# Attention loop: where the scalar engine evacuates the finished group's P·V sums, and at which step the tensor engine switches to weighting values mid-step

A Trainium2 kernel in raw Bass, reviewed for correctness before it was run.

## The reference

~~~python
import numpy as np
import jax
import jax.numpy as jnp
def _softmax(x, axis=-1):
    return jax.nn.softmax(x, axis=axis)
def _gelu(x):
    return jax.nn.gelu(x, approximate=True)
def _silu(x):
    return jax.nn.silu(x)
def _sigmoid(x):
    return jax.nn.sigmoid(x)
def _layernorm(x, axis=-1, eps=1e-05):
    m = jnp.mean(x, axis=axis, keepdims=True)
    v = jnp.var(x, axis=axis, keepdims=True)
    return (x - m) / jnp.sqrt(v + eps)
def _scatter_add(tgt, idx, src, axis=0):
    return tgt.at[idx].add(src)
def _segment_sum(src, seg, n):
    return jax.ops.segment_sum(src, seg, n)
kernel_name = 'mk_lm_tower_d1_tok_ids1024_r4_1a863f'
def setup_inputs(seed: int=0):
    np.random.seed(seed)
    _w = jnp.asarray
    def _rec_inputs():
        import jax
        import jax.numpy as jnp
        _rk = jax.random.key(seed)
        x = jax.random.randint(jax.random.fold_in(_rk, 1), (4, 512), 0, 256, jnp.int32)
        return x
    x = _rec_inputs()
    def _L0_tok_setup():
        import jax, jax.numpy as jnp
        import numpy as np
        B, T, V = (8, 512, 256)
        key = jax.random.key(seed)
        k1, k2, k3, k4, k5 = jax.random.split(key, 5)
        idx = jax.random.randint(k1, (B, T), 0, V)
        v = 0.02 * jax.random.normal(k2, (T, 1), dtype=jnp.float32)
        Wk = 0.02 * jax.random.normal(k3, (V, V), dtype=jnp.float32)
        Wq = 0.02 * jax.random.normal(k4, (V, V), dtype=jnp.float32)
        Wv = 0.02 * jax.random.normal(k5, (V, V), dtype=jnp.float32)
        return {'idx': idx, 'v': v, 'Wk': Wk, 'Wq': Wq, 'Wv': Wv}
    _L0_tok_all = _L0_tok_setup()
    _L0_tok_in = {k: v for k, v in _L0_tok_all.items() if k in ('v', 'Wk', 'Wq', 'Wv')}
    del _L0_tok_all
    def _L0_attn_setup():
        import jax, jax.numpy as jnp
        import numpy as np
        EMBED = 256
        HEADS = 16
        HEAD_DIM = EMBED // HEADS
        key = jax.random.key(seed)
        k1, k2, k3, k4, k5 = jax.random.split(key, 5)
        scale = 1.0 / np.sqrt(EMBED)
        return {'x': jax.random.normal(k1, (4, 512, EMBED), dtype=jnp.float32), 'qkv_w': jax.random.uniform(k2, (3 * EMBED, EMBED), minval=-scale, maxval=scale, dtype=jnp.float32), 'qkv_b': jax.random.uniform(k3, (3 * EMBED,), minval=-scale, maxval=scale, dtype=jnp.float32), 'out_w': jax.random.uniform(k4, (EMBED, EMBED), minval=-scale, maxval=scale, dtype=jnp.float32), 'out_b': jax.random.uniform(k5, (EMBED,), minval=-scale, maxval=scale, dtype=jnp.float32)}
    _L0_attn_all = _L0_attn_setup()
    _L0_attn_in = {k: v for k, v in _L0_attn_all.items() if k in ('qkv_w', 'qkv_b', 'out_w', 'out_b')}
    del _L0_attn_all
    def _L0_ffn_setup():
        import jax, jax.numpy as jnp
        import numpy as np
        LORA_DIM = 16
        LORA_TOKEN_INDEX = 1
        B, S, D, H = (4, 512, 256, 1024)
        key = jax.random.key(seed)
        ks = jax.random.split(key, 6)
        x = jax.random.normal(ks[0], (B, S, D), dtype=jnp.float32)
        W1 = jax.random.normal(ks[1], (H, D), dtype=jnp.float32) * 0.02
        b1 = jnp.zeros((H,), dtype=jnp.float32)
        W2 = jax.random.normal(ks[2], (D, H), dtype=jnp.float32) * 0.02
        b2 = jnp.zeros((D,), dtype=jnp.float32)
        scale = jnp.asarray(0.001, dtype=jnp.float32)
        return {'x': x, 'W1': W1, 'b1': b1, 'W2': W2, 'b2': b2, 'scale': scale}
    _L0_ffn_all = _L0_ffn_setup()
    _L0_ffn_in = {k: v for k, v in _L0_ffn_all.items() if k in ('W1', 'b1', 'W2', 'b2', 'scale')}
    del _L0_ffn_all
    return {'x': x, 'L0_tok_v': _L0_tok_in['v'], 'L0_tok_Wk': _L0_tok_in['Wk'], 'L0_tok_Wq': _L0_tok_in['Wq'], 'L0_tok_Wv': _L0_tok_in['Wv'], 'L0_attn_qkv_w': _L0_attn_in['qkv_w'], 'L0_attn_qkv_b': _L0_attn_in['qkv_b'], 'L0_attn_out_w': _L0_attn_in['out_w'], 'L0_attn_out_b': _L0_attn_in['out_b'], 'L0_ffn_W1': _L0_ffn_in['W1'], 'L0_ffn_b1': _L0_ffn_in['b1'], 'L0_ffn_W2': _L0_ffn_in['W2'], 'L0_ffn_b2': _L0_ffn_in['b2'], 'L0_ffn_scale': _L0_ffn_in['scale']}
def reference(x, L0_tok_v, L0_tok_Wk, L0_tok_Wq, L0_tok_Wv, L0_attn_qkv_w, L0_attn_qkv_b, L0_attn_out_w, L0_attn_out_b, L0_ffn_W1, L0_ffn_b1, L0_ffn_W2, L0_ffn_b2, L0_ffn_scale):
    import jax
    import jax.numpy as jnp
    def _L0_tok_ref(idx, v, Wk, Wq, Wv):
        import jax, jax.numpy as jnp
        import numpy as np
        B, T, V = (8, 512, 256)
        Tn = v.shape[0]
        Vn = Wk.shape[0]
        e = jax.nn.one_hot(idx, Vn, dtype=jnp.float32)
        pos = jnp.arange(Tn)
        rel = jnp.clip(pos[:, None] - pos[None, :], 0)
        pos_embd = jnp.tril(v[rel, 0])
        layer_one = jnp.einsum('ts,bsv->btv', pos_embd, e)
        K = layer_one @ Wk.T
        Q = e @ Wq.T
        attention = jnp.einsum('btv,bsv->bts', Q, K)
        causal = jnp.tril(jnp.ones((Tn, Tn), dtype=bool))
        masked_attention = jnp.where(causal, attention, 0.0)
        output = jnp.einsum('bts,bsv->btv', masked_attention, e @ Wv.T)
        logits = output + 0.001
        return logits
    def _L0_attn_ref(x, qkv_w, qkv_b, out_w, out_b):
        import jax, jax.numpy as jnp
        import numpy as np
        EMBED = 256
        HEADS = 16
        HEAD_DIM = EMBED // HEADS
        b, n, _ = x.shape
        qkv = (jnp.einsum('bne,fe->bnf', x, qkv_w) + qkv_b).reshape(b, n, 3, HEADS, HEAD_DIM)
        q, k, v = (qkv[:, :, 0], qkv[:, :, 1], qkv[:, :, 2])
        scores = jnp.einsum('bnhd,bmhd->bhnm', q, k) / jnp.sqrt(jnp.float32(HEAD_DIM))
        attn = jax.nn.softmax(scores, axis=-1)
        out = jnp.einsum('bhnm,bmhd->bnhd', attn, v).reshape(b, n, EMBED)
        return jnp.einsum('bne,fe->bnf', out, out_w) + out_b
    def _L0_ffn_ref(x, W1, b1, W2, b2, scale):
        import jax, jax.numpy as jnp
        import numpy as np
        LORA_DIM = 16
        LORA_TOKEN_INDEX = 1
        B, S, D, H = (4, 512, 256, 1024)
        Bx, Sx, Dx = x.shape
        Hx = W1.shape[0]
        lt = jax.lax.dynamic_slice_in_dim(x, LORA_TOKEN_INDEX, LORA_DIM, axis=1)
        even = lt[:, ::2, :]
        odd = lt[:, 1::2, :]
        m1 = (even[:, :4, :, None] * odd[:, :4, None, :]).reshape(Bx, Hx, Dx)
        m2 = (even[:, 4:, :, None] * odd[:, 4:, None, :]).reshape(Bx, Dx, Hx)
        h = jnp.einsum('bsd,hd->bsh', x, W1) + scale * jnp.einsum('bsd,bhd->bsh', x, m1) + b1
        h = jax.nn.gelu(h, approximate=False)
        out = jnp.einsum('bsh,oh->bso', h, W2) + scale * jnp.einsum('bsh,boh->bso', h, m2) + b2
        return out
    h = _L0_tok_ref(x, L0_tok_v, L0_tok_Wk, L0_tok_Wq, L0_tok_Wv)
    h = h + _L0_attn_ref(_layernorm(h, axis=-1), L0_attn_qkv_w, L0_attn_qkv_b, L0_attn_out_w, L0_attn_out_b)
    h = h + _L0_ffn_ref(_layernorm(h, axis=-1), L0_ffn_W1, L0_ffn_b1, L0_ffn_W2, L0_ffn_b2, L0_ffn_scale)
    return h
_drawn_inputs = setup_inputs
def setup_inputs(seed=0):
    import zlib
    import numpy as np
    out = dict(_drawn_inputs(seed))
    spreads = {'L0_ffn_b1': (0.0, 0.1), 'L0_ffn_b2': (0.0, 0.1)}
    factors = {}
    for name, (base, spread) in spreads.items():
        noise = np.random.default_rng([zlib.crc32(name.encode()), seed]).standard_normal(out[name].shape)
        drawn = base * np.exp(spread * noise) if base else spread * noise
        out[name] = jnp.asarray(drawn.astype(out[name].dtype))
    for name, factor in factors.items():
        out[name] = (out[name] * factor).astype(out[name].dtype)
    return out
~~~

## The kernel before

This version passed the check below.

Parts that the change does not touch are left out, as marked.

~~~python
from contextlib import ExitStack
from itertools import islice
import numpy as np
import concourse.bass as bass
from concourse import mybir
F32 = mybir.dt.float32
F32R = mybir.dt.float32r
I32 = mybir.dt.int32
ALU = mybir.AluOpType
ACT = mybir.ActivationFunctionType
AX = mybir.AxisListType
P = 128
B, T = 4, 512
D = 256
HID = 1024
HEADS, HD = 16, 16
NT = T // P
ND = D // P
NH = HID // P
GH = 4
NG = HEADS // GH
GR = GH * HD
VW = 32
MAXROW = 96
STK = MAXROW + 2
SLOTS = 3
LEAD = 24
EARLY = 3
WIDE = 44
GELUS = 4
EPS = 1e-5
PROBS = 3
RING = 2
def tower_kernel(nc, A):
    ctx = ExitStack()
    with ctx:
        def sb(name, shape, dt=F32):
            return ctx.enter_context(nc.sbuf_tensor(name, shape, dt))
        def sem(name):
            return ctx.enter_context(nc.semaphore(name))
# ... lines 41 to 105 left out
        def pb(name, shape):
            return ctx.enter_context(nc.psum_tensor(name, shape, F32))
        bank = [pb(f"bank{n}", [P, T])[:, :] for n in range(8)]
        QG, EV, MIX = (0, 1, 2, 3), (0, 1, 2, 3), (0, 1)
        ATT_FIRST, TOK_FIRST = (2, 3, 0, 1), (2, 3, 0, 1)
        ATT, TOK = (4, 4, 4, 4), (7, 5, 6, 4)
        TOK_ORDER = (2, 3, 0, 1)
        TURN, QK, V = ((2, 3), (4, 5), (2, 3)), (4, 5, 2, 3), (2, 3)
        ODD, SUM, UP = 4, (0, 1, 6, 7), (2, 3, 4, 5)
# ... lines 115 to 127 left out
        S = {n: sem(n) for n in (
# ... lines 129 to 145 left out
        COUNT = dict(
# ... lines 147 to 157 left out
        SPLITS = [(toep, 0, T, 0), (wvT, T, ND * D, 0), (wqkvT, 1024, ND * 3 * D, 1), (woT, 2560, ND * D, 1)]
# ... lines 159 to 232 left out
                    first_stacks(seq_waits(sp, b, 1))
                for i in range(NT):
                    wait("out_made", i + 1)
                    sp.dma_start(A["out"][b, P * i:P * (i + 1), :], h[:, i, :]).then_inc(h_free, 16)
            with sp.Fori(0, B - 1) as b:
                sequence(b, True)
            sequence(B - 1, False)
            sp.wait_ge(h_free, 64 * B + 1)
        @block.gpsimd
        def _(pool):
            pool.memset(ident_made, 0.0).then_inc(consts, 1)
            pool.memset(causal[:, :], 1.0).then_inc(consts, 1)
            pool.memset(minus_half[:, :], -0.5).then_inc(consts, 1)
            pool.iota(iota_free[:, :], [[1, D]], base=0, channel_multiplier=0,
                      allow_small_or_imprecise_dtypes=True).then_inc(consts, 1)
            pool.iota(row_id[:, :], [[P, ND]], base=0, channel_multiplier=1,
                      allow_small_or_imprecise_dtypes=True).then_inc(consts, 1)
            pool.wait_ge(consts, 5)
            pool.affine_select(out=ident_made, in_=ident_made, compare_op=ALU.not_equal, fill=1.0,
                               base=0, pattern=[[-1, P]], channel_multiplier=1).then_inc(consts, 1)
            pool.affine_select(out=causal[:, :], in_=causal[:, :], compare_op=ALU.is_ge, fill=0.0,
                               base=0, pattern=[[1, P]], channel_multiplier=-1).then_inc(consts, 1)
            pool.wait_ge(consts, 6)
            pool.tensor_scalar(one_r[:, :], ident_made, 1.0, 0.0, ALU.mult, ALU.add).then_inc(consts, 1)
            for n, (dst, at, width, load) in enumerate(SPLITS):
                pool.wait_ge(w_loaded[load], 32)
                pool.tensor_scalar(flat(dst[0]), wstage[:, at:at + width], 1.0, 0.0, ALU.mult, ALU.add)\
                    .then_inc(split_h, 1)
            pool.memset(v_ext[:, :, :, HD:VW], 0.0).then_inc(v_set, 1)
            pool.wait_ge(v_set, 1)
            pool.memset(v_ext[:, :, :, HD:HD + 1], 1.0).then_inc(v_set, 1)
            pool.memset(f32(q_stack[0:MAXROW, :, :]), 0.0).then_inc(stacks_set, 1)
            pool.memset(f32(k_stack[0:STK, :, :]), 1.0).then_inc(stacks_set, 1)
            pool.wait_ge(small_loaded, 16 * 6)
            def inverse_std(wait, norm, part, first, last):
                wait(f"{norm}_eps", part + 1)
                pool.tensor_tensor(rstd[:, first:last], var_eps[:, first:last], minus_half[:, first:last], ALU.pow)\
                    .then_inc(S[f"{norm}_rstd"], 1)
            inverse_std(seq_waits(pool, 0), "tok", 0, 0, NT)
            def sequence(b, more):
                wait = seq_waits(pool, b)
                pool.wait_ge(h_free, b * 64 + 1)
                for i in range(NT):
                    wait("tok_made", i + 1)
                    pool.tensor_tensor(h[:, i, :], tok[:, i, :], out_bias[:, :], ALU.add)\
                        .then_inc(S["bias_added"], 1)
                inverse_std(wait, "h", 0, 0, 1)
                inverse_std(wait, "h", 1, 1, NT)
                for i in range(4):
                    wait("w1_h", i + 1)
                    cols = slice(D * i, D * (i + 1))
                    pool.tensor_tensor(w1_now[1][:, :, cols], w1_full[:, :, cols], f32(w1_now[0][:, :, cols]),
                                       ALU.subtract).then_inc(S["w1_l"], 1)
                if more:
                    inverse_std(seq_waits(pool, b, 1), "tok", 0, 0, NT)
                wait("h_normed", 1)
                wait("rest_normed", NT - 1)
                for i in range(NT):
                    pool.tensor_tensor(h[:, i, :], h[:, i, :], b2_row[:, :], ALU.add)\
                        .then_inc(S["b2_added"], 1)
            with pool.Fori(0, B - 1) as b:
                sequence(b, True)
            sequence(B - 1, False)
        @block.scalar
        def _(act):
            for j in range(ND):
                act.wait_ge(g_made, j + 1)
                act.activation(g_mat[0][:, j, :], bank[j][:, 0:D], ACT.Copy).then_inc(g_split_h, 1)
            def tok_operands(wait):
                for j in range(ND):
                    for part in range(2):
                        wait("qg_sum", 2 * j + part + 1)
                        act.activation(qgT[part][:, j, :], bank[QG[2 * j + part]], ACT.Copy).then_inc(S["qg_made"], 1)
                for i in range(NT):
                    wait("ev_sum", i + 1)
                    act.activation(ev[:, i, :, :], bank[EV[i]], ACT.Copy).then_inc(S["ev_made"], 1)
            def mix_high(wait, j):
                wait("mix_sum", j + 1)
                act.activation(mixT[0][:, j, :], bank[MIX[j]], ACT.Copy).then_inc(S["mix_h"], 1)
            def tok_out(wait, n, i, banks):
                wait("tok_sum", n + 1)
                act.activation(tok[:, i, :], bank[banks[i]][:, 0:D], ACT.Copy, bias=0.001)\
                    .then_inc(S["tok_made"], 1)
            def turned_high(wait, n, j):
                wait("turned", ND * n + j + 1)
                act.activation(xT[0][:, j, :], bank[TURN[n][j]], ACT.Copy).then_inc(S["xT_h"], 1)
            def qk_high(wait, n):
                f = (2, 0, 3, 1)[n]
                wait("qk_sum", n + 1)
                act.activation(qk[0][:, f, :], bank[QK[n]], ACT.Identity, bias=qk_bias[:, f:f + 1])\
                    .then_inc(S["qk_h"], 1)
            first = seq_waits(act, 0)
            tok_operands(first)
            for j in range(ND):
                mix_high(first, j)
            for i in range(NT):
                tok_out(first, i, i, TOK_FIRST)
            for j in range(ND):
                turned_high(first, 0, j)
            act.wait_ge(small_loaded, 16 * 6)
            for n in range(4):
                qk_high(first, n)
            def sequence(b, more):
                wait, wait_next = seq_waits(act, b), seq_waits(act, b, 1)
                def max_high(g):
                    wait("max_turned", g + 1)
                    act.activation(neg_max[0][:, g % 2, :], bank[7][0:GH * NT, 0:P], ACT.Copy, scale=-1.0)\
                        .then_inc(S["max_h"], 1)
                if more:
                    tok_operands(wait_next)
                max_high(0)
                if more:
                    for j in range(ND):
                        mix_high(wait_next, j)
                for s in range(NG * NT):
                    g, kb = s // NT, s % NT
                    for i in range(GH):
                        n = GH * s + i
                        wait("scoresT", n + 1)
                        if s >= PROBS and i == 0:
                            wait("pv_done", s - PROBS + 1)
                        act.activation(probs_ring[:, s % PROBS, i, :], bank[scoresT_bank(n)], ACT.Exp,
                                       scale=float(HD) ** -0.5).then_inc(S["exped"], 1)
                        if i == 1 and kb == 2 and g + 1 < NG:
                            max_high(g + 1)
                        if i == 1 and kb == 1 and g >= 1:
                            wait("pv_done", NT * g)
                            act.activation(attT[:, :], bank[6], ACT.Copy).then_inc(S["attT_made"], 1)
                turned_high(wait, 1, 0)
                wait("pv_done", NT * NG)
                act.activation(attT[:, :], bank[6], ACT.Copy).then_inc(S["attT_made"], 1)
                act.activation(table_switch[:, 0:1], minus_half[:, 0:1], ACT.Gelu)
                turned_high(wait, 1, 1)
                if more:
                    wait("bias_added", NT)
                    for n, i in enumerate(TOK_ORDER):
                        tok_out(wait_next, n, i, TOK)
                wait("h_normed", 1)
                act.activation(rows[0], xn[:, 0, :], ACT.Copy).then_inc(S["rows_h"], 1)
                wait("h_rstd", 2)
                wait("h_shift", 1)
                for i in range(1, NT):
                    act.activation(xn[:, i, :], h[:, i, :], ACT.Identity, scale=rstd[:, i:i + 1],
                                   bias=shift[:, i:i + 1]).then_inc(S["rest_normed"], 1)
                for j in range(ND):
                    turned_high(wait, 2, j)
                def w1_high(i):
                    wait("w1_made", i + 1)
                    cols = slice(D * i, D * (i + 1))
                    act.activation(w1_now[0][:, :, cols], w1_full[:, :, cols], ACT.Copy).then_inc(S["w1_h"], 1)
                w1_high(0)
                w1_high(1)
                def w2_high(j):
                    wait("w2_made", j + 1)
                    act.activation(w2_now[0][:, j::ND, :], w2_full[:, j::ND, :], ACT.Copy).then_inc(S["w2_h"], 1)
                def hidden_high(k):
                    if k >= RING:
                        wait("hid_used", k - RING + 1)
                    act.wait_ge(S["gelu_made"], b * NH + k + 1)
                    act.activation(hidT[0][:, k % RING, :], gelu[:, k % GELUS, :], ACT.Copy).then_inc(S["hid_h"], 1)
                for k in range(NH):
                    wait("hid_sum", k + 1)
                    if k >= GELUS:
                        wait("hid_l", k - GELUS + 1)
                    act.activation(gelu[:, k % GELUS, :], bank[UP[k % 4]], ACT.Gelu, bias=b1_col[:, k:k + 1])\
                        .then_inc(S["gelu_made"], 1)
                    if more and k == NH - 1:
                        for j in range(ND):
                            turned_high(wait_next, 0, j)
                    if k:
                        hidden_high(k - 1)
                    if k < ND:
                        w2_high(k)
                        w1_high(2 + k)
                hidden_high(NH - 1)
                if more:
                    for n in range(4):
                        qk_high(wait_next, n)
                        if n == 1:
                            act.activation(table_switch[:, 0:1], minus_half[:, 0:1], ACT.Exp)
            with act.Fori(0, B - 1) as b:
                sequence(b, True)
            sequence(B - 1, False)
        @block.vector
        def _(dve):
            def one_hot(step, seq):
                if step < ND:
                    dve.tensor_scalar(onehotT[:, step, :], idx_row[:, :],
                                      row_id[:, step:step + 1], None, ALU.is_equal).then_inc(S["onehot_made"], 1)
                else:
                    i = step - ND
                    dve.tensor_scalar(onehot[:, i, :], iota_free[:, :], idx_col[:, bass.ds(seq * NT + i, 1)], None,
                                      ALU.is_equal).then_inc(S["onehot_made"], 1)
            dve.wait_ge(cols_in, 16)
            dve.tensor_copy(idx_col[:, :], idx_col_i[:, :]).then_inc(idx_ready, 1)
            dve.wait_ge(idx_in, 16)
            dve.wait_ge(consts, 8)
            dve.wait_ge(idx_ready, 1)
            for step in range(6):
                one_hot(step, 0)
            def weight_low(n):
                dst, at, width, _ = SPLITS[n]
                dve.wait_ge(split_h, n + 1)
                dve.tensor_tensor(flat(dst[1]), wstage[:, at:at + width], f32(flat(dst[0])), ALU.subtract)\
                    .then_inc(split_l, 1)
            for j in range(ND):
                dve.wait_ge(g_split_h, j + 1)
                dve.tensor_tensor(g_mat[1][:, j, :], bank[j][:, 0:D], f32(g_mat[0][:, j, :]), ALU.subtract)\
                    .then_inc(split_l, 1)
            for n in (0, 1):
                weight_low(n)
            def mix_low(wait, j):
                wait("mix_h", j + 1)
                dve.tensor_tensor(mixT[1][:, j, :], bank[MIX[j]], f32(mixT[0][:, j, :]), ALU.subtract)\
                    .then_inc(S["mix_l"], 1)
            def att_split(wait, k, banks):
                wait("att_sum", k + 1)
                diag = bank[banks[k]][:, P * k:P * (k + 1)]
                dve.tensor_tensor(diag, diag, causal[:, :], ALU.mult).then_inc(S["att_masked"], 1)
                cols = slice(tri[k], tri[k] + T - P * k)
                wait("att_masked", k + 1)
                dve.tensor_copy(att[0][:, cols], bank[banks[k]][:, P * k:T]).then_inc(S["att_h"], 1)
                wait("att_h", k + 1)
                dve.tensor_tensor(att[1][:, cols], bank[banks[k]][:, P * k:T], f32(att[0][:, cols]),
                                  ALU.subtract).then_inc(S["att_l"], 1)
            def row_stats(wait, src, made, i):
                wait(made, i + 1)
                dve.bn_stats(stats[:, i, :], src[:, i, :])
            def variance(norm, first, last):
                dve.drain()
                for i in range(first, last):
                    dve.bn_aggr(mean_var[:, i, :], stats[:, i, :])
                dve.drain()
                dve.tensor_scalar(var_eps[:, first:last], mean_var[:, first:last, 1], EPS, None, ALU.add)\
                    .then_inc(S[f"{norm}_eps"], 1)
            def apply_norm(wait, dst, src, norm, part, first, last):
                wait(f"{norm}_rstd", part + 1)
                for i in range(first, last):
                    dve.tensor_scalar(dst[:, i, :], src[:, i, :], mean_var[:, i, 0:1], rstd[:, i:i + 1],
                                      ALU.subtract, ALU.mult).then_inc(S[f"{norm}_normed"], 1)
            def turned_low(wait, n, j):
                wait("xT_h", ND * n + j + 1)
                dve.tensor_tensor(xT[1][:, j, :], bank[TURN[n][j]], f32(xT[0][:, j, :]),
                                  ALU.subtract).then_inc(S["xT_l"], 1)
            def qk_low(wait, n):
                f = (2, 0, 3, 1)[n]
                wait("qk_h", n + 1)
                dve.scalar_tensor_tensor(out=qk[1][:, f, :], in0=bank[QK[n]],
                                         scalar=qk_bias[:, f:f + 1], in1=f32(qk[0][:, f, :]),
                                         op0=ALU.add, op1=ALU.subtract).then_inc(S["qk_l"], 1)
            def values(wait, i):
# ... lines 484 to 520 left out
            def sequence(b, more):
# ... lines 522 to 536 left out
                MG = GH * NT
                for n in range(EARLY, MG + 5):
                    max_of(wait, n)
                    if n == MG + 1:
                        max_low(0)
                    if more and n >= MG + 3:
                        mix_low(wait_next, n - MG - 3)
                for n in range(MG + 5, NG * MG):
                    max_of(wait, n)
                    if n % MG == 2 and n > 2 * MG:
                        max_low(n // MG - 1)
                    if n == 3 * MG - 1:
# ... lines 549 to 612 left out
                for k in range(NH):
                    if k == 1:
                        w2_low(1)
                    if more and k == 3:
                        wait_next("tok_made", NT)
                        for i in range(NT):
                            dve.bn_stats(stats[:, i, :], tok[:, i, :])
                        variance("tok", 0, NT)
                    if more and k == 4:
                        apply_norm(wait_next, tok_n, tok, "tok", 0, 0, NT)
                    if more and k >= 5:
                        one_hot(2 * (k - 5), b + 2)
                        one_hot(2 * (k - 5) + 1, b + 2)
                    if more and k == NH - 2:
                        for j in range(ND):
                            turned_low(wait_next, 0, j)
# ... lines 629 to 652 left out
        def _(pe):
# ... lines 654 to 671 left out
            def mix_product(wait, j):
                wait("ev_made", j + 1)
                for part in range(2):
                    for k in range(NT):
                        last = pe.matmul(bank[MIX[j]][:, P * k:T], onehot[:, k, P * j:P * (j + 1)],
                                         toep[part][:, 0:T - P * k], start=(part == 0 and k == 0),
                                         stop=(part == 1 and k == NT - 1))
                last.then_inc(S["mix_sum"], 1)
            def ev_product(wait, i):
# ... lines 681 to 707 left out
            first("ev_made", NT)
            for k in range(NT):
                att_product(first, k, ATT_FIRST)
            for i in range(NT):
                tok_product(first, i, TOK_FIRST)
            def turn(n, src, j, wait_block=None):
                for i in range(NT):
                    if wait_block:
                        wait_block(i)
                    last = pe.transpose(bank[TURN[n][j]][:, P * i:P * (i + 1)],
                                        src[:, i, P * j:P * (j + 1)], ident[:, :])
                last.then_inc(S["turned"], 1)
            def value_products():
                for i in range(NT):
                    last = split_product(bank[V[i // 2]][:, D * (i % 2):D * (i % 2 + 1)],
                                         lambda a, k: xT[a][:, k, P * i:P * (i + 1)],
                                         lambda c, k: wqkvT[c][:, k, 2 * D:3 * D], ND)
                    if i % 2:
                        last.then_inc(S["v_sum"], 1)
            def qk_product(wait, n):
                f = (2, 0, 3, 1)[n]
                if n >= 2:
                    wait("v_made", 2 * n - 2)
                split_product(bank[QK[n]], lambda a, k: wqkvT[a][:, k, P * f:P * (f + 1)],
                              lambda c, k: xT[c][:, k, :], ND).then_inc(S["qk_sum"], 1)
            def scores_for_max(b, ahead, n):
                g, hd, i = n // (GH * NT), n // NT % GH, n % NT
                if n >= 3:
                    seq_waits(pe, b, ahead)("reduced", n - 2)
                if n % (GH * NT) == 0:
                    pe.wait_ge(stack_in[g], b * 96 + (ahead * 96 + 96))
                at = T * hd
                pe.matmul(bank[max_bank(n)], q_stack[0:80, g % SLOTS, at + P * i:at + P * (i + 1)],
                          k_stack[0:80, g % SLOTS, at:at + T], start=True, stop=True).then_inc(S["scores"], 1)
            first("tok_normed", NT)
            for j in range(ND):
                turn(0, tok_n, j)
            pe.wait_ge(split_l, ND + 3)
            pe.wait_ge(v_set, 2)
            first("xT_h", ND)
            first("xT_l", ND)
            for n in (0, 1):
                qk_product(first, n)
            value_products()
            for n in range(EARLY):
                if n < 2:
                    qk_product(first, 2 + n)
                scores_for_max(0, 0, n)
            pe.wait_ge(split_l, ND + len(SPLITS))
            def sequence(b, more):
                wait, wait_next = seq_waits(pe, b), seq_waits(pe, b, 1)
                def turn_max(g):
                    wait("reduced", GH * NT * (g + 1))
                    if g == 1:
                        wait("max_l", 1)
                    elif g >= 2:
                        wait("att_out", g - 1)
                    pe.transpose(bank[7][0:GH * NT, 0:P], row_max[:, g % 2, :], ident[:, :])\
                        .then_inc(S["max_turned"], 1)
                def scoresT_block(s, i):
                    g, kb, n = s // NT, s % NT, GH * s + i
                    if kb == 0 and i == 0:
                        pe.wait_ge(max_in[g], b * 32 + 32)
                    if n >= 3:
                        wait("exped", n - 2 if n < WIDE + 3 else n - 4)
                    if n == WIDE:
                        wait("reduced", NG * MG)
                    pe.matmul(bank[scoresT_bank(n)], k_stack[0:STK, g % SLOTS, T * i + P * kb:T * i + P * (kb + 1)],
                              q_stack[0:STK, g % SLOTS, T * i:T * (i + 1)], start=True, stop=True)\
                        .then_inc(S["scoresT"], 1)
                def weigh_values(s):
                    g, kb = s // NT, s % NT
                    if s == 0:
                        wait("reduced", LEAD)
                    wait("exped", GH * (s + 1))
                    if kb == 0 and g >= 1:
                        wait("attT_made", g)
                    for i in range(GH):
                        last = pe.matmul(bank[6][VW * i:VW * (i + 1), :], v_ext[:, kb, GH * g + i, :],
                                         probs_ring[:, s % PROBS, i, :], start=(kb == 0), stop=(kb == NT - 1))
                    last.then_inc(S["pv_done"], 1)
                def turn_out(g):
                    wait("attT_made", g + 1)
                    if g + 1 < NG:
                        wait("max_l", g + 2)
                    else:
                        wait("att_out", g)
                    for i in range(NT):
                        last = pe.transpose(bank[7][:, P * i:P * (i + 1)], attT[:, P * i:P * (i + 1)], ident[:, :])
                    last.then_inc(S["att_turned"], 1)
                MG = GH * NT
                left = iter(range(EARLY, NG * MG))
                def more_scores(count):
                    for n in islice(left, count):
                        scores_for_max(b, 0, n)
                if more:
                    wait_next("onehot_made", 6)
                    for j in range(ND):
                        for part in range(2):
                            if j:
                                wait("qk_l", 3 + part)
                            qg_product(j, part)
                            more_scores(1)
                    for i in range(NT):
                        ev_product(wait_next, i)
                        more_scores(2)
                    more_scores(MG + 1 - 15)
                    turn_max(0)
                    more_scores(2)
                    for j in range(ND):
                        mix_product(wait_next, j)
                        more_scores(1)
                    more_scores(LEAD - MG - 5)
                    wait_next("mix_l", ND)
                    wait_next("ev_made", NT)
                else:
                    wait("qk_l", 4)
                    more_scores(MG + 1 - EARLY)
                    turn_max(0)
                    more_scores(LEAD - MG - 1)
                for s in range(NG * NT):
                    g, kb = s // NT, s % NT
                    for i in range(GH):
                        scoresT_block(s, i)
                        more_scores(1)
                        if s >= 12 and i == 2:
                            weigh_values(s - 1)
                        if i == 1 and kb == 2 and g + 1 < NG:
                            turn_max(g + 1)
                        if more and i == 1 and s >= 10 and s - 10 < NT:
                            if s == 10:
                                wait("reduced", NG * MG)
                            else:
                                wait_next("att_l", s - 10)
                            att_product(wait_next, s - 10, ATT)
                    if kb == 1 and g >= 1:
                        turn_out(g - 1)
                    if 0 < s < 12:
                        weigh_values(s - 1)
                    if s == 14:
                        wait("att_out", 2)
                        if more:
                            wait_next("att_l", NT)
                        turn(1, xn, 0)
                weigh_values(NG * NT - 1)
                def project(k, i):
                    for n, (a, c) in enumerate(((0, 0), (0, 1), (1, 0))):
                        last = pe.matmul(bank[i][:, 0:D], xT[a][:, k, P * i:P * (i + 1)], woT[c][:, k, :],
                                         start=(k == 0 and n == 0), stop=(k == ND - 1 and n == 2))
                    return last
                wait("xT_h", ND + 1)
                wait("xT_l", ND + 1)
                for i in range(NT):
                    project(0, i)
                turn_out(NG - 1)
                if more:
                    tok_product(wait_next, 2, TOK)
                wait("att_out", NG)
                turn(1, xn, 1)
                if more:
                    tok_product(wait_next, 3, TOK)
                wait("xT_h", 2 * ND)
                wait("xT_l", 2 * ND)
                for i in range(NT):
                    project(1, i).then_inc(S["proj_sum"], 1)
                if more:
                    for i in (0, 1):
                        tok_product(wait_next, i, TOK)
                    wait_next("tok_made", NT)
                wait("h_normed", 1)
                for j in range(ND):
                    last = pe.transpose(bank[ODD][:, P * j:P * (j + 1)], xn[:, 0, P * j:P * (j + 1)], ident[:, :])
                last.then_inc(S["odd_turned"], 1)
                def broadcast(n):
                    for i in range(2):
                        token = 2 * (2 * n + i) + 1
                        for part in range(2):
                            last = pe.matmul(bank[(6, 7, 0, 1)[n]][:, D * i:D * (i + 1)],
                                             one_r[:, token:token + 1].broadcast_to([P, P]), rows[part],
                                             start=(part == 0), stop=(part == 1))
                    last.then_inc(S["bcast"], 1)
                wait("rows_h", 1)
                wait("rows_l", 1)
                broadcast(0)
                turn(2, xn, 0, lambda i: i and wait("rest_normed", i))
                turn(2, xn, 1)
                broadcast(1)
                broadcast(2)
                broadcast(3)
                wait("xT_h", 3 * ND)
                wait("xT_l", 3 * ND)
                def up(k):
                    if k % 2 == 0:
                        wait("w1_h", k // 2 + 1)
                        wait("w1_l", k // 2 + 1)
                    if k >= 4:
                        wait("gelu_made", k - 3)
                    split_product(bank[UP[k % 4]], lambda a, j: w1_now[a][:, j, P * k:P * (k + 1)],
                                  lambda c, j: xT[c][:, j, :], ND).then_inc(S["hid_sum"], 1)
                AHEAD = 4
                for k in range(AHEAD):
                    up(k)
                for k in range(NH):
                    if k < ND:
                        wait("w2_h", k + 1)
                        wait("w2_l", k + 1)
                    if k == 0:
                        wait("w1_made", 4)
                        wait("w2_made", ND)
                    wait("hid_h", k + 1)
                    wait("hid_l", k + 1)
                    for i in range(NT):
                        for n, (a, c) in enumerate(((0, 0), (0, 1), (1, 0))):
                            last = pe.matmul(bank[SUM[i]][:, 0:D],
                                             hidT[a][:, k % RING, P * i:P * (i + 1)], w2_now[c][:, k, :],
                                             start=(k == 0 and n == 0), stop=(k == NH - 1 and n == 2))
                    last.then_inc(S["hid_used"], 1)
                    if k + AHEAD < NH:
                        up(k + AHEAD)
                    if more and k == 3:
                        wait_next("tok_normed", NT)
                        wait("gelu_made", 6)
                        for j in range(ND):
                            turn(0, tok_n, j)
                    if more and k == 5:
                        wait("gelu_made", NH)
                        wait_next("xT_h", ND)
                        wait_next("xT_l", ND)
                        for n in (0, 1):
                            qk_product(wait_next, n)
                    if more and k == 6:
                        value_products()
                if more:
                    for n in range(EARLY):
                        if n < 2:
                            qk_product(wait_next, 2 + n)
                        if n == 2:
                            wait("out_made", NT)
                        scores_for_max(b, 1, n)
            with pe.Fori(0, B - 1) as b:
                sequence(b, True)
            sequence(B - 1, False)
def _layouts(x, tok_v, tok_Wk, tok_Wq, tok_Wv, qkv_w, qkv_b, out_w, out_b, W1, b1, W2, b2, scale):
    idx = np.concatenate([np.asarray(x), np.asarray(x)[:1]])
    qkv_w, qkv_b = np.asarray(qkv_w), np.asarray(qkv_b)
    order = [part * D + (g * GH + hd) * HD + d
             for part in range(2) for g in range(NG) for d in range(HD) for hd in range(GH)]
    rows = np.concatenate([qkv_w[order], qkv_w[2 * D:]])
    return {
        "idx": idx,
        "idx_cols": idx.reshape(B + 1, NT, P)[:, :, ::-1].transpose(2, 0, 1).reshape(P, (B + 1) * NT),
        "v_pad": np.concatenate([np.zeros(P - 1, np.float32), np.asarray(tok_v)[:, 0]]),
        "wq": np.asarray(tok_Wq), "wk": np.asarray(tok_Wk), "wvT": np.asarray(tok_Wv).T,
        "wqkvT": rows.T,
        "qk_bias": qkv_b[order].reshape(4, P).T, "v_bias": qkv_b[2 * D:],
        "woT": np.asarray(out_w).T, "out_bias": np.asarray(out_b),
        "w1T": np.asarray(W1).T.reshape(ND, P, HID).transpose(1, 0, 2), "b1_col": np.asarray(b1).reshape(NH, P).T,
        "w2T": np.asarray(W2).T.reshape(NH, P, D).transpose(1, 0, 2), "b2": np.asarray(b2), "scale": np.asarray(scale).reshape(1),
    }
def kernel(**inputs):
    import concourse.bacc as _bacc
    from concourse.bass_utils import run_bass_kernel_spmd as _run
    names = ["x", "L0_tok_v", "L0_tok_Wk", "L0_tok_Wq", "L0_tok_Wv", "L0_attn_qkv_w", "L0_attn_qkv_b",
# ... lines 971 to 974 left out
    for name, a in laid.items():
        a = np.ascontiguousarray(a)
        arrays[f"in_{name}_dram"] = a
        A[name] = nc.dram_tensor(f"in_{name}_dram", a.shape, mybir.dt.from_np(a.dtype), kind="ExternalInput").ap()
    A["out"] = nc.dram_tensor("out_dram", (B, T, D), F32, kind="ExternalOutput").ap()
# ... lines 980 to 983 left out
~~~

## The change

The attention loop runs 16 steps: scores on the tensor engine, exponentials on the scalar engine, then a weighted sum of values gathered in PSUM bank 6. The change copies a finished group's sums out of bank 6 one exponential earlier in the next group's second step, so that the tensor engine gets the bank and `attT` sooner. It also keeps `weigh_values` at the end of the step through step 12; group 2's last product is still issued before step 13's scores. The mid-step placement then begins with step 13.

~~~diff
--- before.py
+++ after.py
@@ -354,9 +354,9 @@
                         act.activation(probs_ring[:, s % PROBS, i, :], bank[scoresT_bank(n)], ACT.Exp,
                                        scale=float(HD) ** -0.5).then_inc(S["exped"], 1)
                         if i == 1 and kb == 2 and g + 1 < NG:
                             max_high(g + 1)
-                        if i == 1 and kb == 1 and g >= 1:
+                        if i == 0 and kb == 1 and g >= 1:
                             wait("pv_done", NT * g)
                             act.activation(attT[:, :], bank[6], ACT.Copy).then_inc(S["attT_made"], 1)
                 turned_high(wait, 1, 0)
                 wait("pv_done", NT * NG)
@@ -829,9 +829,9 @@
                     g, kb = s // NT, s % NT
                     for i in range(GH):
                         scoresT_block(s, i)
                         more_scores(1)
-                        if s >= 12 and i == 2:
+                        if s >= 13 and i == 2:
                             weigh_values(s - 1)
                         if i == 1 and kb == 2 and g + 1 < NG:
                             turn_max(g + 1)
                         if more and i == 1 and s >= 10 and s - 10 < NT:
@@ -841,9 +841,9 @@
                                 wait_next("att_l", s - 10)
                             att_product(wait_next, s - 10, ATT)
                     if kb == 1 and g >= 1:
                         turn_out(g - 1)
-                    if 0 < s < 12:
+                    if 0 < s < 13:
                         weigh_values(s - 1)
                     if s == 14:
                         wait("att_out", 2)
                         if more:
~~~

## The check

The check is the build for the chip, then a run in the instruction-level simulator with its race detector on. The run must end, and the outputs must be finite and agree with the reference within bounds. The ways it can end:

A. it passes
B. a data race: two accesses to the same memory (SBUF, PSUM or DRAM) that nothing orders, a PSUM bank conflict among them
C. a semaphore race: a wait that different increments can meet, or an increment or clear that is not ordered with a wait and can change what the wait sees
D. deadlock or hang: instructions wait on each other for ever, whether the build finds the cycle, the simulator stops, or the run times out
E. NaN or inf turns up in an output or on the way
F. wrong values: finite, but they differ from the reference by more than the check allows
G. a read of memory that was never written or still holds another tile's data, or an access out of bounds
H. the build refuses the kernel: no space, an operand or instruction that the hardware rules do not allow, or a check of the builder such as low-precision accumulation
I. the chip stops the program with an error

## The review, before the run

**Coverage of the products.** With `if 0 < s < 13`, steps 1 to 12 issue `weigh_values(0..11)`. With `s >= 13 and i == 2`, steps 13 to 15 issue 12 to 14, and the line after the loop issues 15. All 16 are issued once and in order, so `pv_done` still gains 16 per sequence. `attT_made` still gains 3 in the loop plus 1 after it.

**Deadlock at the moved copy.** ACT now waits `pv_done >= 4g` after the exponential n = 16g+4, in step 4g+1.
- That exponential needs `scoresT` 16g+5, which comes from block (4g+1, 0).
- `weigh_values(4g-1)` is issued at the end of step 4g for g = 1, 2, 3 (steps 4, 8, 12), before that block on the same queue. The wait is therefore met by work already ahead of the block.
- The tightest consumer is step 13, i = 2: `weigh_values(12)` waits `exped` 52 and `attT_made` 3. ACT needs only `scoresT` 53 and `pv_done` 12 to get there, and both are issued earlier.
- In step 5, block n = 23 needs `exped` 21, which is exponential 20, before the copy. Nothing cycles. Steps 9 and 13 follow the same pattern, with the 13th using the looser `n - 4` wait.

**Bank 6.** PE writes it in `weigh_values` and ACT reads it in the copy. The copy waits for the group's last product. The next group's first product (`kb == 0 and g >= 1`) waits `attT_made` g. The PSUM page of the Trainium skill says two engines on one bank and quadrant collide; these two waits keep them apart.

**`attT`.** The copy for group g-1 overwrites what `turn_out(g-2)` reads. `turn_out(g-2)` sits at the end of step 4g-3, and `weigh_values(4g-1)` comes later on the same in-order engine, so `pv_done >= 4g` covers it. For the final copy, `turn_out(2)` at step 13 precedes `weigh_values(15)`.

**`probs_ring`.** Three slots. The exponential of step s waits `pv_done` s-2, which means `weigh_values(s-3)` is done. For s = 12, 13, 14, 15 these are products 9, 10, 11, 12, issued in steps 10, 11, 12, 13. For the ring, the late product 11 is needed only by step 14.

**Ordering that was implied before.** `attT_made` used to imply one more exponential. Its waiters are `weigh_values`, which has its own `exped` wait, and `turn_out`, whose bank 7 is protected by `max_l` and `att_out`. Block n = 51 used to follow a wait for `exped` 48 and now has only its own wait for 47. From `WIDE` = 44 the distance `n - 4` fits five banks, so n = 51 reuses the bank of n = 46, which `exped` 47 covers.

**Bank 7 and DVE.** `turn_max` and `turn_out` did not move. `turn_max(2)` at step 6 needs `att_out` 1, which follows `turn_out(0)` at the end of step 5. `attT_made` 1 arrives no later in ACT's program order than before. `turn_max(3)` waits `att_out` 2 in step 10, before `turn_out(2)` writes bank 7.

**`att_product` of the next sequence.** It stays at i = 1 in steps 10 to 13, in bank 4. Its `att_l` waits are untouched, and neither `att_sum` nor `att_l` depends on product 11.

**Last sequence.** With `more` false, only optional next-sequence work is dropped; the waits above, apart from those of `att_product`, are all outside those branches.

**Numerics and build.** Operands, shapes, `start`/`stop` flags and dtypes are unchanged. No new memory is read, and each group still starts with `kb == 0`.

**Least trusted place.** Step 12 into 13 deserves the least trust, because block n = 51 lost an incidental wait and `scoresT_bank` is not shown. The explicit `exped` wait closes it for a five-bank rotation.

Chances: A 93%, B 3%, C 0.5%, D 2%, E 0.3%, F 0.6%, G 0.2%, H 0.2%, I 0.2%.

Forecast: A

## The result

The version passed the check.

## An earlier try

An earlier version of this change failed with a data race:

~~~text
PsumBankConflict: PSUM bank conflict (core 0): PE WRITE(bank5) and the earlier DVE READ(bank5) both use PSUM bank 5, partitions 0-31, and nothing orders them: the earlier instruction is DVE instruction #85 and engine PE is only synchronized with DVE instructions through #83. Two engines may not access one 2048-byte PSUM bank within the same 32-partition quadrant at the same time, reads included and whether or not their bytes overlap (here partitions 0-127 on DVE and 0-127 on PE): the bank is one single-ported RAM per partition and the hardware does not arbitrate. On trn2 the NEFF runs to completion and NRT reports TRAINIUM_NC_ERROR_TYPE_PSUM_COLLISION (NRT_EXEC_COMPLETED_WITH_ERR, code 1004), a colliding read can return corrupted data and a colliding Activation or DVE write is mostly dropped; measured for every pairing of a PE write, an Activation read or write and a DVE read or write in one block, clean across quadrants and across banks. Order the two with a semaphore wait, or put them on different banks. (neuron-cc's scheduler fences such pairs, in a pass concourse does not run; Tile serializes the accesses to each PSUM bank.)
[cut]
~~~

From that version to this one:

~~~diff
--- before.py
+++ after.py
@@ -18,19 +18,19 @@
 ND = D // P
 NH = HID // P
 GH = 4
 NG = HEADS // GH
 GR = GH * HD
 VW = 32
 MAXROW = 96
 STK = MAXROW + 2
 SLOTS = 3
-LEAD = 26
+LEAD = 24
 EARLY = 3
 WIDE = 44
 GELUS = 4
 EPS = 1e-5
 PROBS = 3
 RING = 2
 def tower_kernel(nc, A):
     ctx = ExitStack()
     with ctx:
@@ -349,19 +349,19 @@
                     for i in range(GH):
                         n = GH * s + i
                         wait("scoresT", n + 1)
                         if s >= PROBS and i == 0:
                             wait("pv_done", s - PROBS + 1)
                         act.activation(probs_ring[:, s % PROBS, i, :], bank[scoresT_bank(n)], ACT.Exp,
                                        scale=float(HD) ** -0.5).then_inc(S["exped"], 1)
                         if i == 1 and kb == 2 and g + 1 < NG:
                             max_high(g + 1)
-                        if i == 1 and kb == 1 and g >= 1:
+                        if i == 0 and kb == 1 and g >= 1:
                             wait("pv_done", NT * g)
                             act.activation(attT[:, :], bank[6], ACT.Copy).then_inc(S["attT_made"], 1)
                 turned_high(wait, 1, 0)
                 wait("pv_done", NT * NG)
                 act.activation(attT[:, :], bank[6], ACT.Copy).then_inc(S["attT_made"], 1)
                 act.activation(table_switch[:, 0:1], minus_half[:, 0:1], ACT.Gelu)
                 turned_high(wait, 1, 1)
                 if more:
                     wait("bias_added", NT)
@@ -824,31 +824,31 @@
                     wait("qk_l", 4)
                     more_scores(MG + 1 - EARLY)
                     turn_max(0)
                     more_scores(LEAD - MG - 1)
                 for s in range(NG * NT):
                     g, kb = s // NT, s % NT
                     for i in range(GH):
                         scoresT_block(s, i)
                         more_scores(1)
-                        if s >= 12 and i == 2:
+                        if s >= 13 and i == 2:
                             weigh_values(s - 1)
                         if i == 1 and kb == 2 and g + 1 < NG:
                             turn_max(g + 1)
                         if more and i == 1 and s >= 10 and s - 10 < NT:
                             if s == 10:
                                 wait("reduced", NG * MG)
                             else:
                                 wait_next("att_l", s - 10)
                             att_product(wait_next, s - 10, ATT)
                     if kb == 1 and g >= 1:
                         turn_out(g - 1)
-                    if 0 < s < 12:
+                    if 0 < s < 13:
                         weigh_values(s - 1)
                     if s == 14:
                         wait("att_out", 2)
                         if more:
                             wait_next("att_l", NT)
                         turn(1, xn, 0)
                 weigh_values(NG * NT - 1)
                 def project(k, i):
                     for n, (a, c) in enumerate(((0, 0), (0, 1), (1, 0))):
~~~

## Which parts matter

Each of these was run through the same check:

- the change without its part at lines 358 to 358 (from `if i == 1 and kb == 1 and g >= 1:`) of the kernel before: passed the check
- the change without its part at lines 845 to 845 (from `if 0 < s < 12:`) of the kernel before: deadlocked ("DeadlockException: Deadlock detected! / simulate(): machine quiescent with 27 timeline(s) still parked — deadlock: /   core 0 I-153: parked on SemWait { wait: SyncWait { sync_type: semaphore, id: 156, ant_name: Some("pv_done"), wait_mode: sem_ge_reg, wait_value: None, wait_reg: Some("SP_tmp_150") }, receive_overhead_ns: 0 }")

## Why

**The paired placement.** `if s >= 13 and i == 2:` and `if 0 < s < 13:` split the steps without gap or overlap. Steps 1 to 12 issue products 0 to 11, steps 13 to 15 issue 12 to 14, and the line after the loop issues 15.

The part-out run decides how much this matters. With `0 < s < 12` left in place, step 12 matches neither condition, so product 11 is never issued. That version deadlocked.

In code order, ACT runs exponential 52 (step 13, i = 0), then waits `pv_done` 12, then makes the copy that raises `attT_made` to 3. PE issues block (13, 2), then enters `weigh_values(12)`, which waits `attT_made` 3 before its matmuls. `pv_done` stands at 11, and the twelfth increment would come from that same product 12. ACT waits for PE, and PE waits for ACT's copy.

The message names an SP wait on `pv_done` as the parked entry it prints. The SP line with that wait is left out, so the ACT and PE cycle is derived from the code.

The opposite slip, `s >= 12` with `0 < s < 13`, would issue product 11 twice. On a chip it would be added twice to group 2 and `pv_done` would run one ahead (not run).

**The moved copy.** ACT waits `wait("pv_done", NT * g)` after exponential 16g+4. That exponential needs block (4g+1, 0). Product 4g-1 sits at the end of step 4g, ahead of that block on the same PE queue. The run that left the copy at `i == 1` also passed, so both positions hold.

A copy at `i == 3` would fail in step 13. Exponential 55 needs block (13, 3), which stands behind `weigh_values(12)`, and that waits for the copy (not run).

**Bank 6.** The copy waits for the group's last product. The next group's first product waits `wait("attT_made", g)`. Each of the four heads writes its own 32 partitions (`VW = 32`), so `start=(kb == 0)` opens one accumulation group per quadrant.

**`attT` and `probs_ring`.** `turn_out(g-2)` precedes product 4g-1 on PE, so `pv_done` 4g covers its reads. The exponentials of step s wait `pv_done` s-2, which frees the slot last used in step s-3. Product 11, now one block later, is first needed there by step 14.

**Block n = 51.** It no longer follows product 11's wait for `exped` 48. Its own wait is for 47, enough for a rotation of five banks. `scoresT_bank` is left out, so this rests on the pass.

**The earlier try.** It differed from the kernel before only by `LEAD = 26`. All three changed conditions were still at their old values. It failed with a PE write to bank 5 against a DVE read two instructions past what PE was synchronised with.

`LEAD` sets how many max scores precede the attention loop and the count in `wait("reduced", LEAD)`. The score waits allow a lag of three, 24 is a multiple of three and 26 is not. That fits a three-bank rotation whose phase is tied to `LEAD`, but `max_bank` is left out and the racing write is not identified. This version keeps 24, so that slip is absent.

**Not settled.** No run isolates the `s >= 13` line alone, and nothing shown measures whether the new order is faster.

## On a chip

The pass says nothing about speed on a chip, and no timing is shown. By the PSUM page of the Trainium skill, overlapping accesses by two engines to one bank and quadrant raise an error and can corrupt data, so on a chip the bank 6 hand-off rests on the `pv_done` and `attT_made` waits that the code shows; no chip run is shown.

## The review in hindsight

The forecast was right. Two steps decided it. The first was the product count: "steps 1 to 12 issue `weigh_values(0..11)`" and steps 13 to 15 issue 12 to 14. The part-out run confirms that this count carries the change, because dropping one product deadlocks.

The second was tracing ACT's moved wait back to PE's program order, with step 13 worked as the tightest consumer: "ACT needs only `scoresT` 53 and `pv_done` 12 to get there, and both are issued earlier". That wait for `pv_done` 12 and the wait of `weigh_values(12)` for `attT_made` 3 are the two that close into a cycle when product 11 is missing.

The review also found the wait that block n = 51 loses, and it kept that conclusion conditional on "a five-bank rotation", since `scoresT_bank` is not shown. That was the proper limit. The earlier try's bank 5 conflict came with another value of `LEAD`, which this change does not touch.

## What to carry to other kernels

When a call moves between two guarded places in a loop, list the trips each guard covers and check that every index is issued exactly once. The run with only one of the two guards changed lost one product and deadlocked. When an engine's wait moves earlier, find the producer of that count and check that neither its own waits nor anything ahead of it in its own queue needs work that the waiter does only after that wait. Treat a lead or lookahead constant as part of the bank plan: with `LEAD` 26 in place of 24, the check reported a PSUM bank conflict.
